# A change to a kernel

A Trainium2 kernel in raw Bass. Each change is traced through the code before it is run; then its result is given, and at the end why.

## The inputs

From the reference program:

~~~python
kernel_name = 'mk_adaln_d4_jaxref_r8_5e1dcc'
~~~

The reference program's inputs, by name, type and shape:

~~~text
L0_attn_hidden_states: float32 [4, 512, 256]
L0_attn_conv_w: float32 [8192, 1, 4]
L0_attn_w_qkv: float32 [256, 8192]
L0_attn_w_z: float32 [256, 4096]
L0_attn_w_b: float32 [256, 32]
L0_attn_w_a: float32 [256, 32]
L0_attn_w_out: float32 [4096, 256]
L0_attn_dt_bias: float32 [32]
L0_attn_A_log: float32 [32]
L0_attn_norm_w: float32 [128]
L0_ffn_gate_w: float32 [16, 256]
L0_ffn_w1: bfloat16 [16, 176, 256]
L0_ffn_w2: bfloat16 [16, 256, 176]
L0_ffn_w3: bfloat16 [16, 176, 256]
L0_ffn_sw1: bfloat16 [352, 256]
L0_ffn_sw2: bfloat16 [256, 352]
L0_ffn_sw3: bfloat16 [352, 256]
L0_c: float32 [4, 256]
L0_wmod: float32 [256, 1536]
L1_attn_wq: float32 [256, 3072]
L1_attn_wkv_a: float32 [256, 128]
L1_attn_kv_norm_w: float32 [64]
L1_attn_wkv_b: float32 [64, 4096]
L1_attn_wo: float32 [2048, 256]
L1_ffn_wq_gate: int32 [704, 256]
L1_ffn_s_gate: float32 [704]
L1_ffn_wq_up: int32 [704, 256]
L1_ffn_s_up: float32 [704]
L1_ffn_wq_down: int32 [256, 704]
L1_ffn_s_down: float32 [256]
L1_c: float32 [4, 256]
L1_wmod: float32 [256, 1536]
L2_attn_Wq_w: float32 [256, 256]
L2_attn_Wq_b: float32 [256]
L2_attn_Wo_w: float32 [256, 256]
L2_attn_Wo_b: float32 [256]
L2_attn_rms_w: float32 [256]
L2_ffn_select_weight: float32 [8, 256, 8]
L2_ffn_select_mean_diff: float32 [8, 256]
L2_ffn_imp_center: float32 [8]
L2_ffn_imp_slope: float32 [8]
L2_ffn_lora_update: float32 [8, 256, 8]
L2_ffn_lora_degen: float32 [8, 256, 8]
L2_ffn_bias_w: float32 [8, 256]
L2_ffn_debias_w: float32 [8, 256]
L2_c: float32 [4, 256]
L2_wmod: float32 [256, 1536]
L3_attn_Wq: float32 [256, 256]
L3_attn_Wk: float32 [256, 256]
L3_attn_Wv: float32 [256, 256]
L3_attn_Wo: float32 [256, 256]
L3_ffn_W1: float32 [1024, 256]
L3_ffn_W2: float32 [256, 1024]
L3_ffn_W3: float32 [1024, 256]
L3_c: float32 [4, 256]
L3_wmod: float32 [256, 1536]
~~~

## The kernel

This version passes the check below. Parts that the changes do not touch are left out, as marked.

~~~python
from contextlib import ExitStack
import numpy as np
import concourse.bass as bass
from concourse import mybir
ALU = mybir.AluOpType
ACT = mybir.ActivationFunctionType
AX_X = mybir.AxisListType.X
F32 = mybir.dt.float32
BF16 = mybir.dt.bfloat16
I32 = mybir.dt.int32
P = 128
NB, S, D = 4, 512, 256
# ... lines 13 to 35 left out
def mask_bc(mask, k):
    return mask.unsqueeze(1).to_broadcast([mask.shape[0], k, mask.shape[1]])
# ... lines 38 to 59 left out
class Core:
    def __init__(self, nc, ctx, dram):
# ... lines 62 to 71 left out
        self.neglt = sb("mask_neglt", [P, P])
# ... lines 73 to 81 left out
        self.bank = [ctx.enter_context(nc.psum_tensor(f"bank{i}", [P, 512], F32)) for i in range(8)]
def opening(k):
    nc, d = k.nc, k.dram
    with Phase(nc, "mod") as ph:
# ... lines 86 to 98 left out
        with nc.Block() as block:
            @block.sync
            def _(sp):
# ... lines 102 to 107 left out
                for i, m in enumerate((k.ident, k.le, k.gt, k.neglt, k.causal, k.blockneg)):
# ... lines 109 to 119 left out
            def _(act):
                act.wait_ge(c_in, 16 * LAYERS)
                act.activation(cT[:, :, :, :], cT[:, :, :, :], ACT.Silu).then_inc(silu, 1)
                for l in range(LAYERS):
                    act.wait_ge(gates, l + 1)
                    act.activation(raw[rows(l), :], k.bank[1][rows(l), :], ACT.Copy, scale=4.0).then_inc(raw_s, 1)
# ... lines 126 to 165 left out
def layernorm(k, layer, half, loads=None, fill=None):
    nc = k.nc
    NT = NB * NC
# ... lines 169 to 227 left out
def add_gated(dve, k, half, b, banks, tmp, tmp_s, out_s, n0):
    for i in range(2):
        g = k.gate[:, half, b, :] if isinstance(b, int) else k.gate[:, half, bass.ds(b, 1), :].rearrange("p o d -> p (o d)")
        dve.tensor_tensor(tmp[:, i, :, :], banks[i][:, :].rearrange("p (t d) -> p t d", t=2), mask_bc(g, 2),
# ... lines 232 to 356 left out
HEADS = range(RPH)
# ... lines 358 to 366 left out
    return sum(s % NC > 1 for s in range(t + 1))
def delta_pipeline(k, ph, gates, rates):
    nc, d = k.nc, k.dram
    sb, sem = ph.sb, ph.sem
    wkq = sb("w_kq", [P, KD, 2 * DH])
    wvz = sb("w_vz", [P, KD, 2 * RPH * DH])
    ckq = sb("conv_kq", [P, 2, TAPS])
    cv = sb("conv_v", [P, RPH, TAPS])
    wo = sb("wo", [P, RPH, D])
    wob = sb("wo_gated", [P, RPH, NB, D])
    nw = sb("norm_w", [P, 1])
    kq = sb("kq", [P, 2, 2, NB, S])
    vr = sb("v", [P, RPH, NB, S])
    zs = sb("zs", [P, 2, NB, RPH, DH])
    kt = sb("k_tok", [P, 2, NC - 1, NB, DH])
    cg = sb("cur_gates", [P, 2, RPH, 5, NC, NB])
    ss = sb("ss", [P, 2, 2, NC, NB])
    sse = sb("sse", [P, 2, 2, NC, NB])
    rec = sb("rec", [P, 2, 2, NC, NB])
    vsc = sb("vscale", [P, 2, NC, NB])
    fh = sb("fh", [P, 2, NC, NB])
    f2 = sb("f2", [P, 2, NC, NB])
    R = sb("R", [P, 2, RPH, NC, NB])
    RU = sb("RU", [P, 2, RPH, NC, NB])
    nG = sb("nG", [P, 2, RPH, NC, NB])
    kkm = sb("kkm", [P, NB, P])
    qkm = sb("qkm", [P, NB, P])
    ms = sb("ms", [P, RPH, NB])
    rho = sb("rho", [P, 3, RPH, NB])
    per = lambda name: [sb(f"{name}{j}", [P, NB, P]) for j in HEADS]
    inj, et, vs, ttb = per("inj"), per("et"), per("vs"), per("ttb")
    pto, x0, zz, ww, yy, St = per("pto"), per("x0"), per("zz"), per("ww"), per("yy"), per("S")
    ar = [sb(f"rates{j}", [P, NB * P]) for j in HEADS]
# ... lines 400 to 406 stand in the diff
        v_et v_u v_t v_w v_t0 v_x0 v_u2 v_qs v_o v_y v_s p_y2 p_in p_nt p_pt p_sd""".split()
    hs = [{n: sem(f"{n}{j}") for n in names} for j in HEADS]
    bank = k.bank
    b4 = lambda i: bank[i][:, :].rearrange("p (b n) -> p b n", b=NB)
    Q_BANK, S_BANK, PJ_A, PJ_B, R_BANK = (0, 7), (1, 2), 3, 4, (5, 6)
    halves = (slice(0, HALF), slice(HALF, P))
    LO, HI = halves
    TS, CT, EYE = (3, 0, 2, 0, 2, 0), 1, 3
    MOVED = (slice(1, 4, 2), slice(0, 2), slice(1, 3), slice(0, 2))
    T_AT = (1, 0, 1, 0, 0)
    def power(i, j):
        return c0[j] if i == 0 else c_odd[j] if i % 2 else c_even[j]
    def target(j, p):
        return halves[p if j == 0 else 1 - p]
    rec_chunk = lambda t: (t - 1) % NC
    rec_par = lambda t: (t // NC - (t % NC == 0)) % 2
    next_chunk = lambda t: (t + 1) % NC
    next_par = lambda t: ((t + 1) // NC) % 2
    order = lambda t: max(t, 0)
    key = lambda par, c, b: kq[:, par, 1, b, c * P:(c + 1) * P]
    query = lambda par, c, b: kq[:, par, 0, b, c * P:(c + 1) * P]
    def count(q, n):
        return ITEMS * q + n if q >= 0 else n - V_ITEMS
    def turned(q, n):
        return 2 * NC * max(q, 0) + n
    def raw(q, n):
        if n < V_ITEMS:
            return vr[:, n // NB, n % NB, :]
        return kq[:, (q + 1) % 2, 1 if n < V_ITEMS + K_ITEMS else 0, n % NB, :]
    def taps(n):
        if n < V_ITEMS:
            return cv[:, n // NB, :]
        return ckq[:, 1 if n < V_ITEMS + K_ITEMS else 0, :]
# ... lines 440 to 445 left out
    def each(pe, out_bank, lhs, rhs):
        for b in range(NB):
            last = pe.matmul(bank[out_bank][:, b * P:(b + 1) * P], lhs(b), rhs(b), start=True, stop=True)
        return last
# ... lines 450 to 453 left out
    def project(pe, q, n):
        N = count(q, n)
        if n == 0:
            after(pe, s["v_cv"], N)
            after(pe, s["vz_in"], 32 * q)
        elif n == 1:
            after(pe, s["a_sq"], 2 * NC * q)
# ... lines 461 to 463 left out
            pe.wait_ge(s["v_cv"], N)
        if n == V_ITEMS:
            after(pe, s["kq_in"], 32 * q)
        w = wvz[:, :, n // NB * DH:(n // NB + 1) * DH] if n < V_ITEMS else \
            wkq[:, :, DH:2 * DH] if n < V_ITEMS + K_ITEMS else wkq[:, :, 0:DH]
        for kk in range(KD):
            last = pe.matmul(pj_bank(n), w[:, kk, :], k.hT[:, kk, n % NB, :], start=(kk == 0), stop=(kk == KD - 1))
        last.then_inc(s["t_pj"], 1)
    def project_z(pe, q, m):
        if m == 0:
            pe.wait_ge(s["v_cv"], count(q, V_ITEMS))
        elif m == 4:
            pe.wait_ge(s["a_sq"], turned(q, NC))
        else:
            pe.wait_ge(s["a_z"], 2 * NC * q + m)
        for i in range(2):
            for kk in range(KD):
                last = pe.matmul(bank[PJ_B][:, i * D:(i + 1) * D],
                                 k.hT[:, kk, 2 * (m % 2) + i, m // 2 * P:(m // 2 + 1) * P],
                                 wvz[:, kk, RPH * DH:], start=(kk == 0), stop=(kk == KD - 1))
        last.then_inc(s["t_zp"], 1)
    def turn_kq(pe, q, n):
        if n == 0:
            after(pe, s["a_z"], 2 * NC * q + 4)
            pe.wait_ge(s["a_si"], count(q, V_ITEMS + K_ITEMS))
        if n == NC:
            after(pe, s["a_z"], 2 * NC * q + 8)
            pe.wait_ge(s["a_si"], count(q, ITEMS))
        after(pe, s["a_sq"], turned(q, n) if n % NC or q < 0 else 0)
        f = key if n < NC else query
        each_turned(pe, PJ_B, lambda b: f((q + 1) % 2, n % NC, b)).then_inc(s["t_kq"], 1)
    def rec_free(pe, t, j):
        if t >= 0 and t % NC:
# ... lines 497 to 510 stand in the diff
            after(pe, hs[j]["a_u12"], t)
            for b in range(NB):
                for p in halves:
                    last = pe.matmul(pow_bank(j)[p, b, :], c0[j][p, b, :], turn[j][p, EYE, b, :], start=True, stop=True)
            last.then_inc(hs[j]["t_flip"], 1)
    def next_power(pe, t, i):
        for j in HEADS:
            pe.wait_ge(hs[j]["a_ct"], 5 * t + i + 1)
            after(pe, hs[j]["a_c"], 4 * t + i if i else 0)
        for b in range(NB):
            for p in range(2):
                for j in HEADS:
                    last = pe.matmul(pow_bank(j)[target(j, p), b, :], turn[j][halves[p], CT, b, :], power(i, j)[halves[p], b, :],
                                     start=True, stop=True)
        last.then_inc(s["t_c"], 1)
    def next_turned(pe, t, i):
        for j in HEADS:
            if i:
                pe.wait_ge(hs[j]["v_t"], 5 * t + i)
            else:
                after(pe, hs[j]["a_xs"], t)
        for b in range(NB):
            for p in range(2):
                for j in HEADS:
                    if i < 4:
                        out, moved = turn_bank(j)[target(j, p), b, :, :], turn[j][halves[p], MOVED[i], b, :]
                    else:
                        out, moved = turn_bank(j)[target(j, p), b, T_AT[i], :], turn[j][halves[p], TS[i], b, :]
                    last = pe.matmul(out, power(i, j)[halves[p], b, :], moved, start=True, stop=True)
        last.then_inc(s["t_q"], 1)
    def inverse(pe, t):
        for j in HEADS:
            pe.wait_ge(hs[j]["v_w"], t + 1)
# ... lines 544 to 548 left out
        last.then_inc(s["t_t11"], 1)
# ... lines 550 to 554 left out
        last.then_inc(s["t_inv"], 1)
    def corner_left(pe, t):
# ... lines 557 to 561 left out
        last.then_inc(s["t_xs"], 1)
    def corner(pe, t):
# ... lines 564 to 568 left out
        last.then_inc(s["t_u12"], 1)
    def v_turn(pe, t, j):
        c = rec_chunk(t)
        if c == 0:
            pe.wait_ge(s["a_si"], count(t // NC, V_ITEMS))
        after(pe, s["v_acc"], t)
        each_turned(pe, R_BANK[j], lambda b: vr[:, j, b, c * P:(c + 1) * P]).then_inc(hs[j]["t_vt"], 1)
    def ks(pe, t, j):
        par, c = rec_par(t), rec_chunk(t)
        pe.wait_ge(hs[j]["a_vs"], t + 1)
        after(pe, hs[j]["v_s"], open_chunks(t - 1))
        each(pe, R_BANK[j], lambda b: key(par, c, b), lambda b: St[j][:, b, :]).then_inc(hs[j]["t_ks"], 1)
    def z_prod(pe, t, j):
        h, c = hs[j], rec_chunk(t)
        if c:
            pe.wait_ge(h["v_x0"], carried(t))
        else:
            pe.wait_ge(h["a_vs"], t + 1)
        after(pe, h["a_u12"], t)
        src = x0[j] if c else vs[j]
        each(pe, R_BANK[j], lambda b: ttb[j][:, b, :], lambda b: src[:, b, :]).then_inc(h["t_z"], 1)
    def qs(pe, t, j):
        par, c = rec_par(t), rec_chunk(t)
        pe.wait_ge(hs[j]["a_zs"], t + 1)
        each(pe, R_BANK[j], lambda b: query(par, c, b), lambda b: St[j][:, b, :]).then_inc(hs[j]["t_qs"], 1)
    def pu(pe, t, j):
        h = hs[j]
        pe.wait_ge(h["a_zs"], t + 1)
        if rec_chunk(t):
            pe.wait_ge(h["v_qs"], carried(t))
        after(pe, h["p_pt"], t)
        each(pe, R_BANK[j], lambda b: pto[j][:, b, :], lambda b: zz[j][:, b, :]).then_inc(h["t_pu"], 1)
    def ku(pe, t, j):
        h, par, c = hs[j], rec_par(t), rec_chunk(t)
        pe.wait_ge(h["v_u2"], open_chunks(t))
        if c:
            pe.wait_ge(h["v_o"], carried(t))
        else:
            pe.wait_ge(h["v_y"], t + 1)
        each(pe, R_BANK[j], lambda b: kt[:, par, c, b, :], lambda b: x0[j][:, b, :]).then_inc(h["t_ku"], 1)
    def y_turn(pe, t, j, more=True):
# ... lines 610 to 616 stand in the diff
        for i in HEADS: pe.wait_ge(hs[i]["a_yt"], t + 1)
        if c == 0:
            pe.wait_ge(s["p_wb"], t // NC + 1)
        for b in range(NB):
            last = pe.matmul(bank[R_BANK[b // 2]][:, (b % 2) * D:(b % 2 + 1) * D], ww[j][:, b, :],
                             wob[:, j, b, :], start=(j == 0 and b % 2 == 0), stop=(j == RPH - 1 and b % 2 == 1),
                             skip_group_check=True)
        if j == RPH - 1:
            last.then_inc(s["t_wo"], 1)
    def tensor_stage(pe, t):
        q, a = t // NC, t % NC
        old = rec_chunk(t) > 0
        flip(pe, t)
        if a == 0: project(pe, q, 0)
        if a == 1: project_z(pe, q, 0)
        if a == 2: project(pe, q, 12)
        if a == 3: project_z(pe, q, 6)
        for j in HEADS: v_turn(pe, t, j)
        next_power(pe, t, 0)
        next_turned(pe, t, 0)
        if old:
            for j in HEADS: ks(pe, t, j)
        if a == 0: project(pe, q, 1)
        if a == 1: project(pe, q, 8)
        if a == 2: project(pe, q, 13)
        if a == 3: project_z(pe, q, 7)
        next_power(pe, t, 1)
        next_turned(pe, t, 1)
        for j in HEADS: z_prod(pe, t, j)
        if a == 0: project(pe, q, 2)
        if a == 1: project_z(pe, q, 1)
        if a == 2: turn_kq(pe, q, 0)
        if a == 3: turn_kq(pe, q, 4)
        next_power(pe, t, 2)
        next_turned(pe, t, 2)
        if old:
            for j in HEADS: qs(pe, t, j)
        if a == 0: project(pe, q, 3)
        if a == 1: project(pe, q, 9)
        if a == 2: project(pe, q, 14)
        if a == 3: turn_kq(pe, q, 5)
        next_power(pe, t, 3)
        next_turned(pe, t, 3)
        for j in HEADS: pu(pe, t, j)
        if a == 0: project(pe, q, 4)
        if a == 1:
            project_z(pe, q, 2)
            project(pe, q, 10)
        if a == 2:
            turn_kq(pe, q, 1)
            project(pe, q, 15)
        if a == 3: turn_kq(pe, q, 6)
        next_power(pe, t, 4)
        next_turned(pe, t, 4)
        if a:
            for j in HEADS: ku(pe, t, j)
        if a == 0:
            project(pe, q, 5)
            project(pe, q, 6)
        if a == 1: project_z(pe, q, 3)
        if a == 2:
            turn_kq(pe, q, 2)
# ... lines 679 to 686 stand in the diff
        for j in HEADS: y_turn(pe, t, j)
        if a == 0: project(pe, q, 7)
        if a == 2: project_z(pe, q, 5)
        corner(pe, t)
        for j in HEADS: w_out(pe, t, j)
    def tap(act, q, n):
        N = count(q, n)
        act.wait_ge(s["t_pj"], N + 1)
        if n % NB == 0 and n < V_ITEMS:
            act.wait_ge(hs[n // NB]["t_vt"], NC * q + 1)
        if n == V_ITEMS and q >= 0:
            for j in HEADS: act.wait_ge(hs[j]["t_ks"], carried(NC * q))
        if n == V_ITEMS + K_ITEMS and q >= 0:
            for j in HEADS: act.wait_ge(hs[j]["t_qs"], carried(NC * q))
        act.activation(raw(q, n), pj_bank(n), ACT.Copy, scale=taps(n)[:, TAPS - 1:TAPS]).then_inc(s["a_pj"], 1)
    def silu(act, q, n):
        N = count(q, n)
        act.wait_ge(s["v_cv"], N + 1)
        act.activation(raw(q, n), raw(q, n), ACT.Silu).then_inc(s["a_si"], 1)
    def silu_z(act, q, m):
        act.wait_ge(s["t_zp"], 2 * NC * q + m + 1)
        for j in HEADS: after(act, hs[j]["v_y"], NC * q + m // 2)
        out = zs[:, m // 2 % 2, 2 * (m % 2):2 * (m % 2) + 2, :, :].rearrange("p b j n -> p (b j n)")
        act.activation(out, bank[PJ_B][:, :], ACT.Silu).then_inc(s["a_z"], 1)
    def squares(act, q, n):
        par, N = (q + 1) % 2, turned(q, n)
        act.wait_ge(s["t_kq"], N + 1)
        if n < NC - 1:
            act.activation(kt[:, par, n, :, :], b4(PJ_B), ACT.Copy)
        if q >= 0:
            act.wait_ge(s["t_wo"], NC * q + (2 if n < NC else 3))
        after(act, s["v_ss"], N - 1)
        act.activation(ww[n % 2][:, :, :], b4(PJ_B), ACT.Square).then_inc(s["a_sq"], 1)
    def v_scaled(act, t, j):
        h, par, c = hs[j], rec_par(t), rec_chunk(t)
        act.wait_ge(h["t_vt"], t + 1)
        if c == 0:
            after(act, s["p_vec"], t // NC)
        after(act, h["t_z"], t)
        after(act, h["v_x0"], carried(t - 1))
        for b in range(NB):
            last = act.activation(vs[j][:, b, :], bank[R_BANK[j]][:, b * P:(b + 1) * P], ACT.Copy,
                                  scale=vsc[:, par, c, b:b + 1])
        last.then_inc(h["a_vs"], 1)
    def turned_start(act, t, j):
        act.wait_ge(hs[j]["t_flip"], t + 1)
        act.activation(turn[j][:, CT, :, :], pow_bank(j), ACT.Copy).then_inc(hs[j]["a_ct"], 1)
    def keep_power(act, t, i, j):
        act.wait_ge(s["t_c"], 5 * t + i + 1)
        act.activation(power(i + 1, j)[:, :, :], pow_bank(j), ACT.Copy).then_inc(hs[j]["a_c"], 1)
    def keep_turned(act, t, i, j):
        act.wait_ge(s["t_q"], 5 * t + i + 1)
        act.activation(turn[j][:, CT, :, :], turn_bank(j)[:, :, 1 - T_AT[i], :], ACT.Copy).then_inc(hs[j]["a_ct"], 1)
    def first_block(act, t, j):
        act.wait_ge(s["t_t11"], t + 1)
        act.activation(c_even[j][LO, :, :], turn_bank(j)[LO, :, 0, :], ACT.Copy).then_inc(hs[j]["a_t11"], 1)
    def diagonal(act, t, j):
        act.wait_ge(s["t_inv"], t + 1)
        act.wait_ge(hs[j]["t_z"], t + 1)
        for half in halves:
            last = act.activation(ttb[j][half, :, half], pow_bank(j)[half, :, :], ACT.Copy)
        last.then_inc(hs[j]["a_inv"], 1)
    def left_copy(act, t, j):
        act.wait_ge(s["t_xs"], t + 1)
        act.activation(off[j][HI, :, :], turn_bank(j)[HI, :, 0, :], ACT.Copy).then_inc(hs[j]["a_xs"], 1)
    def corner_copy(act, t, j):
# ... lines 753 to 761 stand in the diff
        after(act, h["t_pu"], t)
        after(act, h["v_u2"], open_chunks(t - 1))
        act.activation(zz[j][:, :, :], b4(R_BANK[j]), ACT.Copy).then_inc(h["a_zs"], 1)
    def mean_sq(act, t, j):
        h = hs[j]
        act.wait_ge(h["v_y"], t + 1)
        after(act, s["p_rho"], t)
        for b in range(NB):
            last = act.activation(zz[j][:, b, :], yy[j][:, b, :], ACT.Square, accum_out=ms[:, j, b:b + 1])
        last.then_inc(h["a_ms"], 1)
    def y_copy(act, t, j):
        q, a = t // NC, t % NC
        act.wait_ge(hs[j]["t_yt"], t + 1)
        if a > 1:
            act.wait_ge(s["v_ss"], turned(q, NC if a == 2 else 2 * NC))
        act.activation(ww[j][:, :, :], b4(R_BANK[j]), ACT.Copy).then_inc(hs[j]["a_yt"], 1)
    def scalar_stage(act, t):
        q, a = t // NC, t % NC
        for j in HEADS: turned_start(act, t, j)
        for j in HEADS: v_scaled(act, t, j)
        if a == 0: tap(act, q, 0)
        if a == 1: silu_z(act, q, 0)
        if a == 2: tap(act, q, 12)
        if a == 3: silu_z(act, q, 6)
        for j in HEADS: keep_power(act, t, 0, j)
        for j in HEADS: keep_turned(act, t, 0, j)
        if a == 0: tap(act, q, 1)
        if a == 1: tap(act, q, 8)
        if a == 2: tap(act, q, 13)
        if a == 3: silu_z(act, q, 7)
        for j in HEADS: keep_power(act, t, 1, j)
        for j in HEADS: keep_turned(act, t, 1, j)
        for j in HEADS: z_copy(act, t, j)
# ... lines 795 to 858 left out
    def convolve(dve, q, n):
        N = count(q, n)
        dve.wait_ge(s["a_pj"], N + 1)
        for i in range(1, TAPS):
            if i > 1:
                dve.wait_ge(s["v_cs"], 2 * N + i - 1)
            y = raw(q, n)[:, i:S]
            dve.scalar_tensor_tensor(y, pj_bank(n)[:, 0:S - i], taps(n)[:, TAPS - 1 - i:TAPS - i], y,
                                     ALU.mult, ALU.add).then_inc(s["v_cs" if i < TAPS - 1 else "v_cv"], 1)
    def norms(dve, q, n):
        N = turned(q, n)
        dve.wait_ge(s["a_sq"], N + 1)
        dve.tensor_reduce(ss[:, (q + 1) % 2, n // NC, n % NC, :], ww[n % 2][:, :, :], AX_X, ALU.add).then_inc(s["v_ss"], 1)
    def key_vectors(dve, q):
        par, n = (q + 1) % 2, max(q, 0)
        dve.wait_ge(s["v_ss"], turned(q, NC))
        dve.tensor_scalar(sse[:, par, 0, :, :], ss[:, par, 0, :, :], 1.0e-6, None, ALU.add).then_inc(s["v_sse"], 1)
        dve.wait_ge(s["v_sse"], 2 * n + 1)
        dve.reciprocal(rec[:, par, 0, :, :], sse[:, par, 0, :, :]).then_inc(s["v_vec"], 1)
        dve.wait_ge(s["v_vec"], 7 * n + 1)
        dve.wait_ge(s["p_cg"], n + 1)
        for j in HEADS:
            dve.tensor_tensor(R[:, par, j, :, :], cg[:, par, j, 1, :, :], rec[:, par, 0, :, :], ALU.mult).then_inc(s["v_vec"], 1)
            dve.tensor_scalar(nG[:, par, j, :, :], cg[:, par, j, 2, :, :], -1.0, None, ALU.mult).then_inc(s["v_vec"], 1)
        dve.wait_ge(s["v_vec"], 7 * n + 5)
        for j in HEADS:
            dve.tensor_tensor(RU[:, par, j, :, :], R[:, par, j, :, :], cg[:, par, j, 3, :, :], ALU.mult).then_inc(s["v_vec"], 1)
    def query_vectors(dve, q):
        par, n = (q + 1) % 2, max(q, 0)
        dve.wait_ge(s["v_ss"], turned(q, 2 * NC))
        dve.tensor_scalar(sse[:, par, 1, :, :], ss[:, par, 1, :, :], 1.0e-6, None, ALU.add).then_inc(s["v_sse"], 1)
        dve.wait_ge(s["v_sse"], 2 * n + 2)
        dve.reciprocal(rec[:, par, 1, :, :], sse[:, par, 1, :, :]).then_inc(s["v_q"], 1)
        dve.wait_ge(s["v_q"], 2 * n + 1)
        dve.tensor_scalar(f2[:, par, :, :], rec[:, par, 1, :, :], 1.0 / (DH * DH), None, ALU.mult).then_inc(s["v_q"], 1)
    def scaled_out(dve, q):
        dve.wait_ge(s["wo_in"], 16 * (q + 1))
        dve.tensor_scalar(wo[:, :, :], wo[:, :, :], nw[:, 0:1], None, ALU.mult).then_inc(s["v_wo"], 1)
# ... lines 897 to 903 stand in the diff
        dve.wait_ge(h["p_in"], order(t) + 1)
        after(dve, h["p_nt"], t + 1)
        after(dve, h["p_pt"], t + 1)
        dve.tensor_tensor_scan(et[j][:, :, :].rearrange("p b n -> p (b n)"), ar[j][:, :],
                               inj[j][:, :, :].rearrange("p b n -> p (b n)"), 0.0, ALU.mult, ALU.add)\
            .then_inc(h["v_et"], 1)
    def start_power(dve, t, j):
        h = hs[j]
        dve.wait_ge(h["v_et"], order(t) + 1)
        dve.wait_ge(s["v_kk"], order(t) + 1)
        after(dve, s["t_q"], 5 * t + 1)
        for half in halves:
            last = dve.tensor_tensor(c0[j][half, :, :], kkm[half, :, half], et[j][half, :, half], ALU.mult)
        last.then_inc(h["v_u"], 1)
    def grow(dve, t, i, j):
        h = hs[j]
        dve.wait_ge(s["t_q"], 5 * t + i + 1)
        if i < 4:
            dve.wait_ge(h["a_ct"], 5 * t + i + 2)
        old, new, add = turn[j][:, TS[i], :, :], turn[j][:, TS[i + 1], :, :], turn_bank(j)[:, :, T_AT[i], :]
        if i == 0 or j == 0:
            last = dve.tensor_tensor(new, old, add, ALU.add)
        else:
            for p in range(2):
                last = dve.tensor_tensor(new[halves[1 - p]], old[halves[p]], add[halves[1 - p]], ALU.add)
        last.then_inc(h["v_t"], 1)
    def last_factor(dve, t, j):
        dve.wait_ge(s["t_c"], 5 * t + 5)
        dve.tensor_tensor(c_odd[j][:, :, :], pow_bank(j), turn[j][:, EYE, :, :], ALU.add).then_inc(hs[j]["v_w"], 1)
    def rhs(dve, t, j):
        h, par, c = hs[j], rec_par(t), rec_chunk(t)
        dve.wait_ge(h["t_ks"], carried(t))
        after(dve, h["t_ku"], open_chunks(t - 1))
        dve.tensor_tensor(x0[j][:, :, :], b4(R_BANK[j]), row_bc(nG[:, par, j, c, :], P), ALU.mult).then_inc(h["v_t0"], 1)
# ... lines 938 to 941 left out
        h, par, c = hs[j], rec_par(t), rec_chunk(t)
# ... lines 943 to 945 left out
    def q_state(dve, t, j):
        h, par, c = hs[j], rec_par(t), rec_chunk(t)
        dve.wait_ge(h["t_qs"], carried(t))
        after(dve, h["t_yt"], t)
        dve.tensor_tensor(yy[j][:, :, :], b4(R_BANK[j]), row_bc(cg[:, par, j, 2, c, :], P), ALU.mult).then_inc(h["v_qs"], 1)
    def output(dve, t, j):
# ... lines 952 to 954 left out
        if c != NC - 1:
            dve.wait_ge(s["a_z"], 2 * NC * (t // NC) + 2 * c + 2)
        else:
            after(dve, s["a_z"], 2 * NC * (t // NC))
        if c:
            dve.wait_ge(h["v_qs"], carried(t))
            dve.tensor_tensor(yy[j][:, :, :], yy[j][:, :, :], b4(R_BANK[j]), ALU.add).then_inc(h["v_o"], 1)
            dve.wait_ge(h["v_o"], carried(t))
            dve.tensor_tensor(yy[j][:, :, :], yy[j][:, :, :], z, ALU.mult).then_inc(h["v_y"], 1)
        else:
            after(dve, h["t_yt"], t)
            dve.tensor_tensor(yy[j][:, :, :], b4(R_BANK[j]), z, ALU.mult).then_inc(h["v_y"], 1)
    def state(dve, t, j):
        h, c = hs[j], rec_chunk(t)
        dve.wait_ge(h["t_ku"], open_chunks(t))
        if c:
            dve.wait_ge(h["p_sd"], inner_chunks(t))
            dve.tensor_tensor(St[j][:, :, :], St[j][:, :, :], b4(R_BANK[j]), ALU.add).then_inc(h["v_s"], 1)
        else:
            after(dve, h["t_qs"], carried(t))
            dve.tensor_copy(St[j][:, :, :], b4(R_BANK[j])).then_inc(h["v_s"], 1)
    def collect(dve, t):
        c = rec_chunk(t)
        dve.wait_ge(s["t_wo"], t + 1)
        for i in range(2):
            x = k.x[:, 2 * i:2 * i + 2, c, :]
            last = dve.tensor_tensor(x, x, bank[R_BANK[i]][:, :].rearrange("p (b n) -> p b n", b=2), ALU.add)
# ... lines 982 to 1035 left out
        par = (q + 1) % 2
# ... lines 1037 to 1039 left out
    def injected(pool, t, j):
        after(pool, hs[j]["v_et"], t)
        if next_chunk(t) == 0:
            pool.wait_ge(s["v_vec"], 7 * (max(t // NC, 0) + 1))
        pool.tensor_tensor(inj[j][:, :, :], mask_bc(k.ident[:, :], NB), row_bc(R[:, next_par(t), j, next_chunk(t), :], P),
                           ALU.mult).then_inc(hs[j]["p_in"], 1)
    def off_diagonal(pool, t, j):
        h = hs[j]
        after(pool, h["v_et"], t)
        after(pool, s["v_kk"], t)
        after(pool, s["t_xs"], t)
        pool.tensor_tensor(off[j][LO, :, :], kkm[LO, :, HI], et[j][LO, :, HI], ALU.mult).then_inc(h["p_nt"], 1)
    def scores(pool, t, j):
        h = hs[j]
        after(pool, s["a_qk"], t)
        after(pool, h["v_et"], t)
        pool.wait_ge(h["t_pu"], t + 1)
        pool.tensor_tensor(pto[j][:, :, :], qkm[:, :, :], et[j][:, :, :], ALU.mult).then_inc(h["p_pt"], 1)
    def faded(pool, t, j):
        h, par, c = hs[j], rec_par(t), rec_chunk(t)
# ... lines 1060 to 1063 left out
    def rms(pool, t):
        par, c = rec_par(t), rec_chunk(t)
# ... lines 1066 to 1069 left out
        pool.tensor_tensor(rho[:, 0, :, :], ms[:, :, :], mask_bc(f2[:, par, c, :], RPH), ALU.mult).then_inc(s["p_r"], 1)
# ... lines 1071 to 1076 left out
        pool.tensor_tensor(rho[:, 2, :, :], rho[:, 1, :, :], mask_bc(fh[:, par, c, :], RPH), ALU.mult).then_inc(s["p_rho"], 1)
# ... lines 1078 to 1084 left out
        par, n = (q + 1) % 2, max(q, 0)
# ... lines 1086 to 1088 left out
        par, n = (q + 1) % 2, max(q, 0)
# ... lines 1090 to 1095 left out
    def gated_out(pool, q):
        pool.wait_ge(s["v_wo"], q + 1)
        pool.wait_ge(s["t_wo"], NC * q + 1)
        for j in HEADS:
            last = pool.tensor_tensor(wob[:, j, :, :], mask_bc(wo[:, j, :], NB), k.gate[:, 0, :, :], ALU.mult)
# ... lines 1101 to 1106 left out
        for j in HEADS: injected(pool, t, j)
        if a == 3: value_scale(pool, q)
        for j in HEADS: off_diagonal(pool, t, j)
        if inner:
            for j in HEADS: faded(pool, t, j)
        for j in HEADS: scores(pool, t, j)
        rms(pool, t)
        for j in HEADS: normed(pool, t, j)
        if a == 3: query_scale(pool, q)
    zeroed = (*ttb, *pto, *x0, *zz, *ww, *yy, *vs, *St, *et, zs, wob, vsc, fh, f2, nG, cg, rec, vr)
    with nc.Block() as block:
        @block.sync
        def _(sp):
            sp.dma_start(wkq[:, :, :], d["L0_wkq"][0]).then_inc(s["kq_in"], 16)
            sp.dma_start(ckq[:, :, :], d["L0_ckq"][0]).then_inc(s["kq_in"], 16)
            sp.dma_start(wvz[:, :, :], d["L0_wvz"][0]).then_inc(s["vz_in"], 16)
            sp.dma_start(cv[:, :, :], d["L0_cv"][0]).then_inc(s["vz_in"], 16)
            sp.dma_start(nw[:, :], d["L0_attn_norm_w"].unsqueeze(1)).then_inc(s["vz_in"], 16)
            for j in HEADS:
                sp.dma_start(turn[j][:, EYE, :, :], d["idstack"]).then_inc(s["vz_in"], 16)
            for j in HEADS:
                sp.dma_start(ar[j][:, :], rates[0, j, 0].partition_broadcast(P)).then_inc(hs[j]["ar_in"], 16)
            sp.wait_ge(s["t_pj"], K_ITEMS + Q_ITEMS)
            sp.wait_ge(s["v_cv"], K_ITEMS + Q_ITEMS)
            sp.dma_start(wkq[:, :, :], d["L0_wkq"][1]).then_inc(s["kq_in"], 16)
            sp.dma_start(ckq[:, :, :], d["L0_ckq"][1]).then_inc(s["kq_in"], 16)
            sp.wait_ge(s["vz_in"], 16 * 5)
            sp.wait_ge(s["kq_in"], 16 * 4)
            for j in HEADS: sp.wait_ge(hs[j]["ar_in"], 16)
        @block.tensor
        def _(pe):
            pe.wait_ge(s["kq_in"], 32)
            for n in range(V_ITEMS, ITEMS):
# ... lines 1140 to 1147 stand in the diff
            for n in range(V_ITEMS, ITEMS):
                tap(act, -1, n)
                silu(act, -1, n)
            act.wait_ge(s["init_s"], len(zeroed))
            for n in range(2 * NC):
                squares(act, -1, n)
            qk_copy(act, -1)
        @block.vector
        def _(dve):
            for n in range(V_ITEMS, ITEMS):
                convolve(dve, -1, n)
            for n in range(2 * NC):
                norms(dve, -1, n)
            dve.wait_ge(s["init_s"], len(zeroed))
            key_vectors(dve, -1)
            query_vectors(dve, -1)
            for j in HEADS: decay(dve, -1, j)
            kk_mask(dve, -1)
            for j in HEADS: start_power(dve, -1, j)
        @block.gpsimd
        def _(pool):
            for v in zeroed:
                pool.memset(v[tuple([slice(None)] * len(v.shape))], 0.0).then_inc(s["init_s"], 1)
            pool.memset(kq[:, 1, :, :, S - P:], 0.0)
            pool.memset(gates[:, KH * RPH:, :, :, :], 0.0)
            pool.wait_ge(s["init_s"], len(zeroed))
            next_gates(pool, -1, 0)
            for j in HEADS: injected(pool, -1, j)
            value_scale(pool, -1)
            query_scale(pool, -1)
    ph.clear()
    with nc.Fori(0, KH - ROUND + 1, ROUND) as kh:
        with nc.Block() as block:
            @block.sync
            def _(sp):
                for t in range(STAGES):
                    q, a = t // NC, t % NC
                    for j in HEADS:
                        after(sp, hs[j]["v_et"], t)
                        kn = kh + (t + 1) // NC
                        sp.dma_start(ar[j][:, :], rates[bass.ds(kn, 1), j, next_chunk(t)].rearrange("o n -> (o n)")
                                     .partition_broadcast(P)).then_inc(hs[j]["ar_in"], 16)
                    if a == 0:
                        after(sp, s["p_wb"], q)
                        sp.dma_start(wo[:, :, :], d["L0_wo"][bass.ds(kh + q, 1)].rearrange("o p j n -> p (o j) n"))\
                            .then_inc(s["wo_in"], 16)
                    if a == 2:
                        sp.wait_ge(s["t_pj"], count(q, ITEMS))
                        sp.wait_ge(s["v_cv"], count(q, ITEMS))
                        sp.dma_start(wkq[:, :, :], d["L0_wkq"][bass.ds(kh + (q + 2), 1)].rearrange("o p k n -> p (o k) n"))\
                            .then_inc(s["kq_in"], 16)
                        sp.dma_start(ckq[:, :, :], d["L0_ckq"][bass.ds(kh + (q + 2), 1)].rearrange("o p g t -> p (o g) t"))\
                            .then_inc(s["kq_in"], 16)
                    if a == 3:
                        sp.wait_ge(s["t_zp"], 2 * NC * (q + 1))
                        sp.dma_start(wvz[:, :, :], d["L0_wvz"][bass.ds(kh + (q + 1), 1)].rearrange("o p k n -> p (o k) n"))\
                            .then_inc(s["vz_in"], 16)
                        sp.dma_start(cv[:, :, :], d["L0_cv"][bass.ds(kh + (q + 1), 1)].rearrange("o p g t -> p (o g) t"))\
                            .then_inc(s["vz_in"], 16)
                for j in HEADS: sp.wait_ge(hs[j]["ar_in"], 16 * STAGES)
                sp.wait_ge(s["wo_in"], 16 * ROUND)
                sp.wait_ge(s["kq_in"], 32 * ROUND)
                sp.wait_ge(s["vz_in"], 32 * ROUND)
# ... lines 1211 to 1259 left out
        bank = k.bank
# ... lines 1261 to 1311 left out
def expert_mlp(k, tag, tiles, up, shares, w2):
    nc = k.nc
    LAG = 2
    with Phase(nc, tag) as ph:
# ... lines 1316 to 1324 left out
        bank = k.bank
        every = NB * tiles
        slot = lambda n: parts[:, n % (LAG + 1)]
        with nc.Block() as block:
# ... lines 1329 to 1351 left out
            def _(act):
                def high(n):
                    act.wait_ge(hid_s, n + 1)
                    after(act, down_s, n - LAG)
                    act.activation(slot(n)[:, 0, :], hid[:, n % 2, :], ACT.Copy).then_inc(high_s, 1)
                def middle(n):
                    act.wait_ge(rest_s, n + 1)
                    act.activation(slot(n)[:, 1, :], rest[:, n % 2, :], ACT.Copy).then_inc(mid_s, 1)
# ... lines 1360 to 1398 left out
def experts(k):
    nc, d = k.nc, k.dram
    NT = NB * NC
    E = EXPERTS
    with Phase(nc, "moe") as ph:
# ... lines 1404 to 1408 left out
        with Phase(nc, "route") as p2:
# ... lines 1410 to 1413 left out
            key = p2.sb("key", [P, NT, 8])
# ... lines 1415 to 1433 left out
            with nc.Block() as block:
# ... lines 1435 to 1452 left out
                def _(act):
# ... lines 1454 to 1456 left out
                    act.activation(idb[:, :], k.ident[:, :], ACT.Copy).then_inc(cst, 1)
                    for i in range(2):
                        act.activation(part(0, i), hv(i), ACT.Copy).then_inc(hi_s, 1)
                    for i in range(2):
                        act.wait_ge(r_s, i + 1)
                        act.activation(part(1, i), rest[:, 0, :, :], ACT.Copy).then_inc(mid_s, 1)
                    for i in range(2):
                        act.wait_ge(turned, i + 1)
                        act.activation(shT[:, 2 * i:2 * i + 2, :].rearrange("p b n -> p (b n)"), bankb(i), ACT.Copy)\
                            .then_inc(kept, 1)
                @block.gpsimd
                def _(pool):
                    pool.memset(key[:, :, :], -1.0).then_inc(zero, 1)
# ... lines 1470 to 1473 left out
                def _(dve):
# ... lines 1475 to 1479 left out
                    dve.tensor_copy(key[:, :, 0:2], m8[:, :, 0:2]).then_inc(keys, 1)
# ... lines 1481 to 1484 left out
                    for t in range(NT):
                        dve.match_replace(mr[:, t, :], key[:, t, :], sc[:, t, :], -2.0).then_inc(mark, 1)
# ... lines 1487 to 1527 left out
def quantised_mlp(k):
    nc, d = k.nc, k.dram
    with Phase(nc, "qmlp") as ph:
# ... lines 1531 to 1543 left out
        with nc.Block() as block:
            @block.vector
            def _(dve):
# ... lines 1547 to 1551 left out
                dve.tensor_tensor(dw[:, :, :], dw[:, :, :], mask_bc(sd[:, :], NH1), ALU.mult).then_inc(made, 1)
        ph.clear()
        gated_mlp(k, "qmlp_run", NH1, float_up(k, w), dw, silu_scale=su[:, 0, :], up_scale=su[:, 1, :])
def hadamard_mlp(k):
    nc, d = k.nc, k.dram
    with Phase(nc, "hmlp") as ph:
        w = ph.sb("w", [P, KD, 2, HID3])
        dw = ph.sb("dw", [P, NH3, D])
        with Phase(nc, "fwht") as p2:
# ... lines 1561 to 1568 left out
            with nc.Block() as block:
# ... lines 1570 to 1594 left out
                def _(act):
                    for i in range(NH3 // 2):
                        act.wait_ge(turned, i + 1)
                        act.activation(dw[:, 2 * i:2 * i + 2, :].rearrange("p m n -> p (m n)"), k.bank[i][:, :], ACT.Copy,
# ... lines 1599 to 1601 left out
def attend(k, tag, heads, group, qT, kT, values, oT, blocks=None):
    nc = k.nc
    with Phase(nc, tag) as ph:
# ... lines 1605 to 1619 left out
        bank = k.bank
        wide = 2 * P // group if group > 2 else P // group
        own = P // group
        order = [g * group + i for g in range(heads // group)
# ... lines 1624 to 1626 left out
        with nc.Block() as block:
            @block.tensor
            def _(pe):
                def scores(h, t):
                    n = NC * h + t
                    head = order[h]
# ... lines 1633 to 1644 left out
                def weigh_pair(h):
# ... lines 1646 to 1649 left out
                    for j in range(NC):
                        for i in (h, h + 1):
                            head = order[i]
# ... lines 1653 to 1733 left out
            def _(act):
# ... lines 1735 to 1744 left out
                def keep(h, t):
# ... lines 1746 to 1748 left out
                    act.activation(pt[:, h % 4, 0:t + 1, t * P:(t + 1) * P],
                                   bank[4 + t % 2][:, 0:keys(t)].rearrange("p (j n) -> p j n", n=P), ACT.Copy).then_inc(kept, 1)
                for h in range(heads + 3):
# ... lines 1752 to 1756 left out
                    if h >= 3 and (h - 1) % group == 0:
                        g = (h - 1) // group - 1
                        act.wait_ge(summed, group // 2 * (g + 1))
                        act.activation(oT[:, g, :], bank[6 + g % 2][:, :], ACT.Copy).then_inc(out, 1)
# ... lines 1761 to 1789 left out
def latent_attention(k):
    nc, d = k.nc, k.dram
    HG = 2
    with Phase(nc, "mla") as ph:
# ... lines 1794 to 1800 left out
        with Phase(nc, "absorb") as p2:
# ... lines 1802 to 1812 left out
            with nc.Block() as block:
# ... lines 1814 to 1830 left out
                def _(act):
                    for i in range(4):
                        act.wait_ge(q_s, i + 1)
                        for kk in range(KD):
                            last = act.activation(wA[:, kk, 4 * i:4 * i + 4, 0:RANK],
                                                  k.bank[i][:, kk * 4 * RANK:(kk + 1) * 4 * RANK].rearrange("p (h n) -> p h n", h=4),
                                                  ACT.Copy)
                        last.then_inc(kept, 1)
                    for i in range(4):
                        act.wait_ge(v_s, i + 1)
                        act.activation(wvo[:, 2 * i:2 * i + 2, :].rearrange("p g n -> p (g n)"), k.bank[4 + i][:, :], ACT.Copy)\
# ... lines 1842 to 1861 left out
        with nc.Fori(0, NB) as b:
            with Phase(nc, "mla_prep") as p2:
                names = "ht kv raw sq sse rs nrm nw rot rots lat kt ktt vps qa qx qn qs qc qd".split()
                s = {n: p2.sem(n) for n in names}
                with nc.Block() as block:
# ... lines 1867 to 1893 left out
                    def _(act):
                        act.wait_ge(s["kv"], 1)
                        act.activation(raw[:, :, :].rearrange("p t n -> p (t n)"), k.bank[0][:, :], ACT.Copy).then_inc(s["raw"], 1)
# ... lines 1897 to 1901 left out
                        for h in range(H1):
                            act.wait_ge(s["qa"], h + 1)
                            act.activation(q[0:RANK, h, :], k.bank[2 + h % 4][0:RANK, :], ACT.Copy, scale=SC).then_inc(s["qn"], 1)
                        act.wait_ge(s["kt"], 1)
                        act.activation(kT[:, :], k.bank[1][:, :], ACT.Copy).then_inc(s["ktt"], 1)
                        act.wait_ge(s["lat"], 1)
                        for i in range(2):
                            act.activation(vp[:, i, :, i * RANK:(i + 1) * RANK], kv[:, :, 0:RANK], ACT.Copy).then_inc(s["vps"], 1)
# ... lines 1910 to 1927 left out
                    def _(dve):
# ... lines 1929 to 1931 left out
                        for h in range(H1):
                            if h == 2:
# ... lines 1934 to 1937 left out
                                dve.tensor_tensor(kv[:, :, 0:RANK], kv[:, :, 0:RANK], mask_bc(nw[:, :], NC), ALU.mult)\
# ... lines 1939 to 1951 left out
def head_values(act, vp, src, done):
    n = P // DK2
    for t in range(NC):
        for g in range(KD):
            dst = vp[:, t, g * n * P:g * n * P + n * (P + DK2)].rearrange("p (h n) -> p h n", h=n)[:, :, 0:DK2]
            last = act.activation(dst, src(t, g).rearrange("p (h n) -> p h n", h=n), ACT.Copy)
# ... lines 1958 to 1964 left out
def rotary_prep(k, w, keys, values):
    nc, d = k.nc, k.dram
    G = P // DK2
    with Phase(nc, "rot_prep") as ph:
# ... lines 1969 to 1981 left out
        bank = k.bank
        with nc.Block() as block:
# ... lines 1984 to 2028 left out
            def _(act):
                for s in range(NB + 1):
                    if s < NB:
                        for i in range(2):
# ... lines 2033 to 2035 left out
                            act.activation(htok[:, s % 2, 2 * i:2 * i + 2, :].rearrange("p t d -> p (t d)"), bank[i][:, :],
                                           ACT.Copy).then_inc(tok, 1)
# ... lines 2038 to 2042 left out
                    if s > 0:
                        b = s - 1
                        for kk in range(KD):
                            act.wait_ge(xt, KD * b + kk + 1)
                            after(act, qp, 2 * KD * (b - 1))
                            act.activation(xnT[:, b % 2, kk, :], bank[2 + kk][:, :], ACT.Copy, scale=w["rms"][:, kk:kk + 1])\
# ... lines 2049 to 2055 left out
                        for i in range(2):
                            act.wait_ge(vt, 2 * b + i + 1)
                            act.activation(values[:, b, 2 * i:2 * i + 2, :, 0:DK2].rearrange("p t h n -> p (t h) n"),
                                           bank[2 + i][:, :].rearrange("p (h n) -> p h n", n=DK2), ACT.Copy).then_inc(vts, 1)
            @block.gpsimd
            def _(pool):
                for b in range(NB):
# ... lines 2063 to 2065 left out
                    pool.tensor_tensor(hb[:, b % 2, :, :], htok[:, b % 2, :, :], mask_bc(w["bo"][:, :], NC), ALU.add)\
                        .then_inc(biased, 1)
                    pool.wait_ge(biased, b + 1)
                    pool.tensor_tensor(hb[:, b % 2, :, :], hb[:, b % 2, :, :], mask_bc(k.gate[:, 0, b, :], NC), ALU.mult)\
# ... lines 2070 to 2073 left out
            def _(dve):
                rope = lambda i: mask_bc(w["rope"][:, i, :], KD)
# ... lines 2076 to 2095 left out
def rotary_attend(k, w, keys, values):
    nc = k.nc
    with Phase(nc, "rot_att") as ph:
# ... lines 2099 to 2111 left out
        bank = k.bank
# ... lines 2113 to 2138 left out
        with nc.Block() as block:
# ... lines 2140 to 2234 left out
            def _(dve):
# ... lines 2236 to 2260 left out
                def add_out(b):
                    for i in range(2):
# ... lines 2263 to 2265 left out
                        dve.tensor_tensor(tmp[:, i, :, :], ring(("out", b, i))[:, :].rearrange("p (t d) -> p t d", t=2),
                                          mask_bc(k.gate[:, 0, b, :], 2), ALU.mult).then_inc(gated, 1)
# ... lines 2268 to 2281 left out
            def _(act):
# ... lines 2283 to 2289 left out
                def take(G):
                    act.wait_ge(weighed, G + 1)
                    after(act, back, G - 1)
                    act.activation(raw[:, G % 2, :], bank[7][:, :], ACT.Copy).then_inc(taken, 1)
                def keep_out(b):
                    after(act, projected, 2 * b)
                    for kk in range(KD):
                        act.wait_ge(turned_out, KD * b + kk + 1)
                        act.activation(oT[:, kk, :], ring(("kept", b, kk))[:, :], ACT.Copy).then_inc(kept, 1)
# ... lines 2299 to 2344 left out
def block_prepare(k, w, keys, queries, values):
    nc = k.nc
    with Phase(nc, "blk_prep") as ph:
        projected, evicted, vproj, vkept = (ph.sem(n) for n in ("projected", "evicted", "vproj", "vkept"))
        bank = k.bank
        with nc.Block() as block:
# ... lines 2351 to 2381 left out
            def _(act):
                for b in range(NB):
                    for i in range(2):
                        act.wait_ge(vproj, 2 * b + i + 1)
                        act.activation(values[:, b, 2 * i:2 * i + 2, :, :].rearrange("p t h n -> p (t h n)"), bank[i][:, :],
                                       ACT.Copy).then_inc(vkept, 1)
        ph.clear()
def block_attend(k, w, keys, queries, values):
# ... lines 2390 to 2392 left out
    with Phase(nc, "blk_att") as ph:
# ... lines 2394 to 2404 left out
        bank = k.bank
# ... lines 2406 to 2438 left out
        with nc.Block() as block:
# ... lines 2440 to 2531 left out
            def _(dve):
# ... lines 2533 to 2559 left out
                def add_out(b):
                    for i in range(2):
# ... lines 2562 to 2564 left out
                        dve.tensor_tensor(tmp[:, i, :, :], ring(("out", b, i))[:, :].rearrange("p (t d) -> p t d", t=2),
                                          mask_bc(k.gate[:, 0, b, :], 2), ALU.mult).then_inc(gated, 1)
# ... lines 2567 to 2580 left out
            def _(act):
# ... lines 2582 to 2589 left out
                def take(G):
                    act.wait_ge(summed, G + 1)
                    after(act, shared, G - HPG + 1)
                    act.activation(sums[:, G % HPG, :], bank[7][:, :], ACT.Copy).then_inc(taken, 1)
# ... lines 2594 to 2642 left out
def low_rank_update(k):
    nc, d = k.nc, k.dram
    N, R = LN_N, LN_N * LN_S
    with Phase(nc, "lora") as ph:
# ... lines 2647 to 2662 left out
        key = ph.sb("key", [P, NC, 8])
# ... lines 2664 to 2677 left out
        with nc.Block() as block:
            @block.vector
            def _(dve):
                dve.memset(neg[:, :], -1.0).then_inc(made, 1)
                dve.memset(key[:, :, :], -1.0).then_inc(made, 1)
# ... lines 2683 to 2689 left out
        with nc.Fori(0, NB) as b:
            with Phase(nc, "lora_run") as p2:
                s = {n: p2.sem(n) for n in names}
                pr_bank = k.bank[2][:, :].rearrange("p (t n) -> p t n", t=NC)
                with nc.Block() as block:
# ... lines 2695 to 2719 left out
                    def _(act):
                        for i in range(2):
                            act.wait_ge(s["tk"], i + 1)
                            act.activation(htok[:, 2 * i:2 * i + 2, :].rearrange("p t d -> p (t d)"), k.bank[i][:, :], ACT.Copy)\
# ... lines 2724 to 2735 left out
                        act.activation(bT[:, :, :].rearrange("p t n -> p (t n)"), k.bank[3][:, :], ACT.Copy).then_inc(s["btc"], 1)
                    @block.vector
                    def _(dve):
                        dve.tensor_copy(ht[:, :, :], seq(k.hT, b)).then_inc(s["ht"], 1)
                        for t in range(NC):
                            dve.wait_ge(s["tok"], t // 2 + 1)
                            after(dve, s["nn"], t - 1)
                            dve.tensor_tensor(diff[:, t % 2, :, :], mask_bc(htok[:, t, :], N), mb[:, :, :], ALU.subtract)\
# ... lines 2744 to 2752 left out
                        dve.tensor_tensor(sc[:, :, :], sc[:, :, :], mask_bc(sl[:, 1, :], NC), ALU.subtract).then_inc(s["st"], 1)
                        dve.wait_ge(s["st"], 2)
                        dve.tensor_tensor(sc[:, :, :], sc[:, :, :], mask_bc(sl[:, 0, :], NC), ALU.mult).then_inc(s["st"], 2)
# ... lines 2756 to 2759 left out
                        dve.tensor_copy(key[:, :, 0:1], m8[:, :, 0:1]).then_inc(s["keys"], 1)
                        dve.wait_ge(s["keys"], 1)
                        for t in range(NC):
                            dve.match_replace(mr[:, t, :], key[:, t, :], gt[:, t, :], -2.0).then_inc(s["mark"], 1)
# ... lines 2764 to 2932 left out
~~~

## The check

Each version is built for the chip and then run in the instruction-level simulator with its race detector on. The run must end, and the outputs must be finite and agree with the reference within bounds. A version can fail by a data race, a semaphore race, a deadlock, NaN or inf, wrong values, a read of memory that it has not written, or a refusal by the build. The simulator fills memory that was never written with NaN and refuses most reads of bytes that still belong to an earlier tile.

## Change 1, to the kernel above

~~~diff
--- before.py
+++ after.py
@@ -400,7 +400,7 @@
     small = lambda name: [sb(f"{name}{j}", [P, NB, HALF]) for j in HEADS]
     c0, c_odd, c_even, off = small("c0"), small("c_odd"), small("c_even"), small("off")
     turn = [sb(f"turned{j}", [P, 4, NB, HALF]) for j in HEADS]
-    names = """vz_in kq_in wo_in init_s t_pj t_zp t_kq t_c t_q t_inv t_t11 t_xs t_u12 t_kk t_qk t_wo a_pj a_si a_z a_sq
+    names = """vz_in kq_in wo_in init_s t_pj t_zp t_kq t_c t_q t_inv t_t11 t_xs t_u12 t_kk t_wo a_pj a_si a_z a_sq
         a_qk v_cs v_cv v_ss v_sse v_vec v_q v_wo v_kk v_acc p_cg p_vec p_fs p_fh p_wb p_r p_rho""".split()
     s = {n: sem(n) for n in names}
     names = """ar_in t_flip t_vt t_ks t_z t_qs t_pu t_ku t_yt a_ct a_c a_inv a_t11 a_xs a_u12 a_vs a_zs a_ms a_yt
@@ -497,14 +497,15 @@
             pe.wait_ge(hs[j]["v_s"], open_chunks(t))
         elif t >= 0:
             pe.wait_ge(hs[j]["v_o"], carried(t))
-    def kk_prod(pe, t):
-        rec_free(pe, t, 0)
+    def pair_bank(i):
+        return bank[R_BANK[i]][:, :].rearrange("p (b a n) -> p b a n", b=2, a=2)
+    def kk_qk_prod(pe, t):
+        for j in HEADS: rec_free(pe, t, j)
         par, c = next_par(t), next_chunk(t)
-        each(pe, R_BANK[0], lambda b: key(par, c, b), lambda b: key(par, c, b)).then_inc(s["t_kk"], 1)
-    def qk_prod(pe, t):
-        rec_free(pe, t, 1)
-        par, c = next_par(t), next_chunk(t)
-        each(pe, R_BANK[1], lambda b: key(par, c, b), lambda b: query(par, c, b)).then_inc(s["t_qk"], 1)
+        for b in range(NB):
+            last = pe.matmul(pair_bank(b // 2)[:, b % 2, :, :], key(par, c, b), kq[:, par, :, b, c * P:(c + 1) * P],
+                             start=True, stop=True)
+        last.then_inc(s["t_kk"], 1)
     def flip(pe, t):
         for j in HEADS:
             after(pe, hs[j]["v_u"], t)
@@ -610,7 +611,8 @@
         h = hs[j]
         pe.wait_ge(h["p_y2"], t + 1)
         if more:
-            pe.wait_ge(s["a_qk"] if j else s["v_kk"], t + 1)
+            pe.wait_ge(s["v_kk"], t + 1)
+            pe.wait_ge(s["a_qk"], t + 1)
         each_turned(pe, R_BANK[j], lambda b: yy[j][:, b, :]).then_inc(h["t_yt"], 1)
     def w_out(pe, t, j):
         c = rec_chunk(t)
@@ -679,8 +681,7 @@
             turn_kq(pe, q, 3)
         if a == 3: turn_kq(pe, q, 7)
         inverse(pe, t)
-        kk_prod(pe, t)
-        qk_prod(pe, t)
+        kk_qk_prod(pe, t)
         if a == 1: project(pe, q, 11)
         if a == 2: project_z(pe, q, 4)
         corner_left(pe, t)
@@ -753,9 +754,11 @@
         act.wait_ge(s["t_u12"], t + 1)
         act.activation(ttb[j][LO, :, HI], pow_bank(j)[LO, :, :], ACT.Copy).then_inc(hs[j]["a_u12"], 1)
     def qk_copy(act, t):
-        act.wait_ge(s["t_qk"], order(t) + 1)
+        act.wait_ge(s["t_kk"], order(t) + 1)
         for j in HEADS: after(act, hs[j]["p_pt"], t + 1)
-        act.activation(qkm[:, :, :], b4(R_BANK[1]), ACT.Copy).then_inc(s["a_qk"], 1)
+        for i in range(2):
+            last = act.activation(qkm[:, 2 * i:2 * i + 2, :], pair_bank(i)[:, :, 0, :], ACT.Copy)
+        last.then_inc(s["a_qk"], 1)
     def z_copy(act, t, j):
         h = hs[j]
         act.wait_ge(h["t_z"], t + 1)
@@ -897,7 +900,9 @@
     def kk_mask(dve, t):
         dve.wait_ge(s["t_kk"], order(t) + 1)
         for j in HEADS: after(dve, hs[j]["p_nt"], t + 1)
-        dve.tensor_tensor(kkm[:, :, :], b4(R_BANK[0]), mask_bc(k.neglt[:, :], NB), ALU.mult).then_inc(s["v_kk"], 1)
+        for i in range(2):
+            last = dve.tensor_tensor(kkm[:, 2 * i:2 * i + 2, :], pair_bank(i)[:, :, 1, :], mask_bc(k.neglt[:, :], 2), ALU.mult)
+        last.then_inc(s["v_kk"], 1)
     def decay(dve, t, j):
         h = hs[j]
         dve.wait_ge(h["ar_in"], 16 * (order(t) + 1))
@@ -1140,8 +1145,7 @@
                 project(pe, -1, n)
             for n in range(2 * NC):
                 turn_kq(pe, -1, n)
-            kk_prod(pe, -1)
-            qk_prod(pe, -1)
+            kk_qk_prod(pe, -1)
         @block.scalar
         def _(act):
             act.wait_ge(s["kq_in"], 32)
~~~

### Trace

1. The hunks, in order.
 - Names: `t_qk` is dropped from the list of semaphores.
 - Tensor: `kk_prod` and `qk_prod` become `kk_qk_prod`, which writes banks 5 and 6 through `pair_bank` and increments `t_kk` once.
 - `y_turn`: both heads now wait on `v_kk` and `a_qk`.
 - `tensor_stage`: one call replaces two.
 - `qk_copy` (ScalarE): waits on `t_kk` and reads `a=0` of both banks into `qkm`.
 - `kk_mask` (VectorE): reads `a=1` of both banks into `kkm`.
 - Prologue: one call replaces two.

2. Names. Is any use of `t_qk` left? The printed users were `qk_prod` and `qk_copy`, and both are rewritten. `pair_bank` is a nested function next to its users, and `R_BANK = (5, 6)` is already set. No printed line still asks for the old name.

3. Shapes and operands. `kq` is `[P, 2, 2, NB, S]`, with index 0 the query and 1 the key.
 - The moving operand `kq[:, par, :, b, c*P:(c+1)*P]` is [128, 2, 128], or 256 columns. Its inner run is contiguous and its outer step is NB*S = 2048 elements.
 - The output `pair_bank(b // 2)[:, b % 2, :, :]` is [128, 2, 128] fp32, 1024 bytes inside one 2 KiB bank.
 - b=0: bank 5, columns 0 to 255. b=1: bank 5, 256 to 511. b=2 and b=3: bank 6, the same two halves. Nothing overlaps.

4. Values. The stationary operand is `key`, so `a=0` holds key.T @ query, as the old `qk_prod` gave, and `a=1` holds key.T @ key. `qk_copy` takes index 0 and `kk_mask` takes index 1. For i=0 the target is `2*i:2*i+2` = batches 0 and 1, and for i=1 it is 2 and 3. The mask is broadcast to [128, 2, 128], equal to its operand. The values agree.

5. Does the second `start=True` in a bank spoil the first result? The Trainium skill's PSUM page says that the flag clears the written bits over the bank, not the data. Each matmul here is a complete product, and nothing accumulates onto b=0 afterwards. The data of b=0 survives the start of b=1.

6. Overwrite of earlier contents. The first matmul now follows `rec_free` for both heads.
 - At t=0 these are the `v_o` waits.
 - At t=1 they are `v_s >= open_chunks(1)` for j=0 and j=1.
 - At a later t with t % NC = 0 they are `v_o` again.
 So VectorE's last reads of both R banks come before the writes. At t=-1 `rec_free` waits for nothing, and no printed prologue work uses banks 5 or 6 earlier.

7. Overwrite of the new contents. `y_turn(pe, t, 0)` writes bank 5, which now has two readers, and bank 6 likewise. Both waits stand before `each_turned`: `v_kk >= t+1` and `a_qk >= t+1`. Each increment hangs on the second of two instructions of an engine. ScalarE and VectorE queues are strict FIFO and completion follows the last one, so the earlier read in bank 5 is covered in practice. At t=0 both need 1, at t=5 both need 6, and at the last stage STAGES.

8. Counts. `kk_qk_prod` increments `t_kk` once a stage. Both readers wait for `order(t)+1`: the prologue wants 1, and after `ph.clear()` stage 0 wants 1 and stage 5 wants 6. Two consumers waiting on one monotone semaphore are harmless. `a_qk` and `v_kk` still rise by one a stage.

9. Could a cycle arise? `qk_copy` waits for `p_pt >= t+1`, made by `scores`, which needs `t_pu >= t+1`; that is issued before `kk_qk_prod`. `kk_mask` wants `p_nt >= t+1`, made by `off_diagonal` from `v_et` of the stage before. `y_turn` for j=0 already needed `p_y2`, which comes after `scores` in the Pool order. The new wait of head 0 on `a_qk` is met unless ScalarE places `y_copy` before `qk_copy`. Likewise, the product's extra wait on head 1 is met unless VectorE places `kk_mask` before that head's `state` or `output`. The full vector and scalar stage orders are left out, so no cycle is shown.

10. Are the two readers kept apart? Formerly VectorE read `b4(R_BANK[0])`, bank 5, and ScalarE read `b4(R_BANK[1])`, bank 6. Now both engines wait on the same event:
 - ScalarE: `act.wait_ge(s["t_kk"], order(t) + 1)`, then reads bank 5 and then bank 6, on all 128 partitions.
 - VectorE: `dve.wait_ge(s["t_kk"], order(t) + 1)`, then reads bank 5 and then bank 6, on all 128 partitions.
 The columns are disjoint (a=0 against a=1), but the bank and all four quadrants are the same. The PSUM page states that two different engines on one bank × quadrant collide, reads against reads included, even at disjoint columns. The chip does not arbitrate, and the reads return wrong data.

11. Is there some other wait that orders them? `qk_copy` adds only `p_pt` and `kk_mask` adds only `p_nt`. `p_pt` comes from `scores`, which waits on `a_qk >= t`, `v_et >= t` and `t_pu >= t+1`. None of these is the current `kk_mask`. `p_nt` comes from `off_diagonal`, which waits on `v_et`, `v_kk` and `t_xs` of the earlier stage, so it is not the current `qk_copy`. Neither `a_qk >= t+1` stands before `kk_mask` nor `v_kk >= t+1` before `qk_copy`. At t=5 both may start when `t_kk` reaches 6. In the prologue VectorE may be late because of `key_vectors` and `decay`, but that is timing and not an edge.

12. How do other shared banks fare? `keep_turned` on ScalarE and `grow` on VectorE both read `turn_bank(j)` after `t_q`. `grow` has `dve.wait_ge(h["a_ct"], 5 * t + i + 2)` for i < 4, exactly the completion of that `keep_turned`; they write different slots of `turn` (CT=1 against TS[i+1] in {0, 2}). That wait serves only to separate two reads of one bank. For i=4 there is no ScalarE read. The changed pair lacks any such wait.

13. Weighing. Shapes, values, counts and overwrites close. The possible cycles depend on unseen stage orders and have no support in print. The unordered read pair on banks 5 and 6 recurs at every stage, released by one semaphore on two engines. The forecast is a PSUM bank conflict between `qk_copy` and `kk_mask`, reported as a race. The remaining doubt is whether the detector treats two reads as a conflict.

Verdict before the run: it fails with a data race (chance of passing: 13 in 100).

### Result

The version failed with a data race.

~~~text
PsumBankConflict: PSUM bank conflict (core 0): DVE READ(bank5) and the earlier Activation READ(bank5) both use PSUM bank 5, partitions 0-31, and nothing orders them: the earlier instruction is Activation instruction #48 and engine DVE is only synchronized with Activation instructions through #47.
Prior Instruction I-737 : ACT Activation wait:S[dh_t_kk]>=1 out=[dt.float32@dh_qkm_set:[[512, 128], [1, 256]]] in=[dt.float32@bank5_set:[[512, 128], [256, 2], [1, 128]], 0, 1, 0] func=ActivationFunctionType.Copy 
Current Instruction I-832 : DVE TensorTensor wait:S[dh_t_kk]>=1 out=[dt.float32@dh_kkm_set:[[512, 128], [1, 256]]] in=[dt.float32@bank5_set+128:[[512, 128], [256, 2], [1, 128]], dt.float32@mask_neglt_set:[[128, 128], [0, 2], [1, 128]]] op=AluOpType.mult 
~~~

## Trying a fix

Steps 10 and 11 found this: VectorE's `kk_mask` (I-832) and ScalarE's `qk_copy` (I-737, Activation #48) both wait only for `dh_t_kk` >= 1 before reading bank 5; VectorE is synchronized through #47. `kk_mask` must additionally wait for the current `a_qk`, which covers bank 6 too.

~~~diff
--- before.py
+++ after.py
@@ -900,4 +900,5 @@
     def kk_mask(dve, t):
         dve.wait_ge(s["t_kk"], order(t) + 1)
+        dve.wait_ge(s["a_qk"], order(t) + 1)
         for j in HEADS: after(dve, hs[j]["p_nt"], t + 1)
         for i in range(2):
~~~

The increment of `a_qk` hangs on the second ScalarE read, so the wait puts both reads before both VectorE reads; `order(t) + 1` fits the prologue and every stage. The new risk is a cycle, if ScalarE before `qk_copy` needs VectorE work placed after `kk_mask`. In the prologue there is none: `norms` comes earlier. In the stages `p_pt` needs only work before the product, while the full orders are left out. A pass is likely. Chance of passing: 84 in 100.

The patched version passed the check.

The run confirms that the added `a_qk` wait ends the conflict without a deadlock; the patched version was not run on a chip. The patch cures the fault and keeps the merged product. It gives up overlap of `qk_copy` and `kk_mask` even on different banks. Step 11's other edge, `v_kk` before `qk_copy`, is another place.

The forecast's stage part rested on left-out lines.

## Why change 1 failed

The deciding rule is the Trainium skill's PSUM page: two engines on one bank and quadrant collide, reads against reads and disjoint columns included. Before the change `kk_mask` read only bank 5 and `qk_copy` only bank 6, so separate banks protected the same two readers. A chip would be harmed when the reads overlap: wrong data and status 1004.

The trace in hindsight. The forecast was right, by the right cause. Step 10 decided it, and step 11 closed the escape by finding no wait of either reader on the other.

Step 9 rested on left-out stage orders and on the unseen increment of `p_y2`; it showed no cycle. The failing run stopped at the conflict and so did not test that. The patched version keeps the merged product and head 0's wait on `a_qk`, and it ran to the end, so these make no cycle there. The doubt of step 13, whether two reads count as a conflict, is settled by the message: READ against READ is refused.

To carry over. When a change packs two results into one PSUM bank, list the engines that read or write each bank. Look for an order made by semaphore waits, directly or through other engines, between any two of them that touch the same quadrant, even if both only read and their columns are disjoint.
